# A change to a kernel

A Trainium2 kernel in raw Bass. Each change is traced through the code before it is run; then its result is given, and at the end why.

## The inputs

From the reference program:

~~~python
kernel_name = 'mk_adj_resnorm_d2_adj_r2_4374d4'
_drawn_inputs = setup_inputs
def setup_inputs(seed: int=0):
    np.random.seed(seed)
    _w = jnp.asarray
    def _rec_inputs():
        import jax
        import jax.numpy as jnp
        _gk = jax.random.key(seed)
        x = 7.22e-05 + 1 * jax.random.normal(jax.random.fold_in(_gk, 1), (1354, 512), jnp.float32)
        _a = jax.random.bernoulli(jax.random.fold_in(_gk, 2), 0.0118168, (1354, 1354))
        _a = jnp.logical_or(_a, jnp.eye(1354, dtype=bool))
        _af = _a.astype(jnp.float32)
        _af = _af * jax.random.uniform(jax.random.fold_in(_gk, 3), (1354, 1354), jnp.float32, 0.05, 1)
        adj = _af
        return (x, adj)
    x, adj = _rec_inputs()
    def _L0_gnn_setup():
        import jax, jax.numpy as jnp
        import numpy as np
        N = 4096
        IN_FEATURES = 512
        OUT_FEATURES = 512
        key = jax.random.key(seed)
        k_x, k_adj, k_w, k_b = jax.random.split(key, 4)
        x = jax.random.normal(k_x, (N, IN_FEATURES), dtype=jnp.float32)
        adj = jax.random.uniform(k_adj, (N, N), dtype=jnp.float32)
        stdv = 1.0 / np.sqrt(OUT_FEATURES)
        weight = jax.random.uniform(k_w, (IN_FEATURES, OUT_FEATURES), dtype=jnp.float32, minval=-stdv, maxval=stdv)
        bias = jax.random.uniform(k_b, (OUT_FEATURES,), dtype=jnp.float32, minval=-stdv, maxval=stdv)
        return {'x': x, 'adj': adj, 'weight': weight, 'bias': bias}
    _L0_gnn_all = _L0_gnn_setup()
    _L0_gnn_in = {k: v for k, v in _L0_gnn_all.items() if k in ('weight', 'bias')}
    del _L0_gnn_all
    def _L1_gnn_setup():
        import jax, jax.numpy as jnp
        import numpy as np
        N = 4096
        D = 512
        def adjacent_mat(adj):
            adj = adj + jnp.eye(adj.shape[0], dtype=adj.dtype)
            deg = jnp.sum(adj, axis=1)
            dinv = jnp.where(deg > 0, deg ** (-0.5), 0.0).astype(adj.dtype)
            return dinv[:, None] * adj * dinv[None, :]
        key = jax.random.key(seed)
        k1, k2 = jax.random.split(key)
        x = jax.random.normal(k1, (N, D), dtype=jnp.float32)
        Coefficient2 = 1e-08 * jnp.ones((N, N), dtype=jnp.float32)
        A = jax.random.uniform(k2, (N, N), dtype=jnp.float32)
        return {'x': x, 'Coefficient2': Coefficient2, 'A': A}
    _L1_gnn_all = _L1_gnn_setup()
    _L1_gnn_in = {k: v for k, v in _L1_gnn_all.items() if k in ()}
    del _L1_gnn_all
    return {'x': x, 'adj': adj, 'L0_gnn_weight': _L0_gnn_in['weight'], 'L0_gnn_bias': _L0_gnn_in['bias']}
def setup_inputs(seed=0):
    import zlib
    import numpy as np
    out = dict(_drawn_inputs(seed))
    spreads = {}
    factors = {}
    for name, (base, spread) in spreads.items():
        noise = np.random.default_rng([zlib.crc32(name.encode()), seed]).standard_normal(out[name].shape)
        drawn = base * np.exp(spread * noise) if base else spread * noise
        out[name] = jnp.asarray(drawn.astype(out[name].dtype))
    for name, factor in factors.items():
        out[name] = (out[name] * factor).astype(out[name].dtype)
    return out
~~~

## The kernel

This version passes the check below. Lines that stand in the diff are not repeated here, as marked.

~~~python
from contextlib import ExitStack
import numpy as np
import concourse.bass as bass
# ... lines 4 to 15 stand in the diff
    first = start + head
    with eng.Fori(0, (stop - tail - first) // 2) as t:
        for k0 in (first, first + 1):
            step(t * 2 + k0, t + k0 // 2, k0 % 2)
    for k in range(stop - tail, stop):
# ... lines 21 to 31 stand in the diff
        def sb(name, shape, dt=F32):
            return ctx.enter_context(nc.sbuf_tensor(name, shape, dt))
        def sem(name):
            return ctx.enter_context(nc.semaphore(name))
        raw = [sb(f"raw{i}", [P, SW]) for i in range(2)]
        high = [sb(f"high{i}", [P, SW], F32R) for i in range(2)]
        low = [sb(f"low{i}", [P, SW], F32R) for i in range(2)]
        s_high = sb("s_high", [P, NB, D], F32R)
# ... lines 40 to 76 stand in the diff
        high_ready = sem("high_ready")
        low_ready = sem("low_ready")
        step_done = sem("step_done")
# ... lines 80 to 103 stand in the diff
        @block.sync
        def _(sp):
# ... lines 106 to 148 stand in the diff
                pool.tensor_tensor(residual[par][:, :], residual[par][:, :], bias_sb[:, :],
                                   ALU.add).then_inc(residual_ready, 1)
            def add_adj(k, half, kpar):
# ... lines 152 to 168 stand in the diff
                pool.wait_ge(low_ready, NB * LAP + k - 1)
                pool.tensor_tensor(raw[par][:, :].rearrange("p (j c) -> p j c", c=P),
# ... lines 171 to 183 stand in the diff
                eng.wait_ge(lap_scaled, k + 1)
            else:
                eng.wait_ge(raw_loaded[par], (half + 1 + loads_before(phase, par)) * 16)
        def two_on(phase, k, half, kpar):
            if isinstance(k, int) and k + 2 >= NB:
                k = k + 2 - NB
                return phase + 1, k, k // 2, k % 2
            return phase, k + 2, half + 1, kpar
        @block.scalar
        def _(act):
            def split_high(phase, k, half, kpar):
                par = (NB * phase + kpar) % 2
                width = D if phase == XW else SW
                wait_raw(act, phase, k, half, kpar)
                act.activation(high[par][:, 0:width], raw[par][:, 0:width],
                               ACT.Copy).then_inc(high_ready, 1)
            split_high(XW, 0, 0, 0)
            for kb in range(KB):
# ... lines 202 to 359 stand in the diff
                def step(k, half, kpar):
                    s = k + NB * phase
                    par = (NB * phase + kpar) % 2
                    pe.wait_ge(low_ready, s + 1)
                    before = phase - 1 if known(k, 0, 2) else phase
                    if before in (XW, LAP):
                        pe.wait_ge(mover_low, s - 1)
# ... lines 367 to 383 stand in the diff
    import concourse.bacc as bacc
    from concourse.bass_utils import run_bass_kernel_spmd
# ... lines 386 to 409 stand in the diff
~~~

## The check

Each version is built for the chip and then run in the instruction-level simulator with its race detector on. The run must end, and the outputs must be finite and agree with the reference within bounds. A version can fail by a data race, a semaphore race, a deadlock, NaN or inf, wrong values, a read of memory that it has not written, or a refusal by the build. The simulator fills memory that was never written with NaN and refuses most reads of bytes that still belong to an earlier tile. The race detector takes semaphore waits and drains, with what follows from them, as order. Queue order serves between TensorE's matmuls and transposes, except in the row-tile case below; on another engine it does not order a compute instruction's write after an earlier compute instruction's read, whatever the distance. It also counts as data races, when nothing orders them, two engines on one PSUM bank and 32-partition quadrant, reads included; two matmuls from different row tiles of one tiling mode into one bank and quadrant; and two Pool instructions in which different Q7 cores both read or both write the same 16 partitions, the cores being counted from each operand's start partition. A wait on an engine's compute instruction covers its earlier compute instructions. Most reads of SBUF or PSUM bytes last written under another tensor's name are refused, padding included.

## Change 1, to the kernel above

~~~diff
--- before.py
+++ after.py
@@ -4,12 +4,21 @@
 from concourse import mybir
 F32 = mybir.dt.float32
 F32R = mybir.dt.float32r
+BF16 = mybir.dt.bfloat16
 ALU = mybir.AluOpType
 ACT = mybir.ActivationFunctionType
 AX = mybir.AxisListType
 P = 128
+Q = 32
+FROM, SPARE = 2 * Q, 3 * Q
 XW, AS, LAP, AZ = range(4)
 EPS = 1e-5
+WARMING = 9
+def layout_of_last_block(rows):
+    twice = P - rows
+    once = rows - twice
+    assert 0 < twice <= FROM and 0 < once <= Q
+    return twice, once
 def steps(eng, start, stop, head, tail, step):
     for k in range(start, start + head):
         step(k, k // 2, k % 2)
@@ -21,11 +30,13 @@
         step(k, k // 2, k % 2)
 def known(k, low, high):
     return isinstance(k, int) and low <= k < high
-def gcn_resnorm(nc, x_rows, x_strips, w, bias, adj_strips, adjt_strips, out):
+def gcn_resnorm(nc, n_rows, x_rows, x_strips, w, bias, adj_strips, adjt_strips, diagonals, masks, out):
     NB, _, D = x_rows.shape
     KB = D // P
     SW = NB * P
-    assert NB % 2 == 1 and NB >= 5
+    LAST = NB - 1
+    TWICE, ONCE = layout_of_last_block(n_rows - LAST * P)
+    assert NB % 2 == 1 and NB >= 9 and KB * D <= 2 * SW
     def loads_before(phase, par):
         return sum(1 for s in range(NB * phase) if s % 2 == par and s // NB != LAP)
     with ExitStack() as ctx:
@@ -40,37 +51,46 @@
         s_low = sb("s_low", [P, NB, D], F32R)
         x1_high = sb("x1_high", [P, NB, D], F32R)
         x1_low = sb("x1_low", [P, NB, D], F32R)
-        w_raw = sb("w_raw", [P, KB, D])
+        x1_last = sb("x1_last", [P, D])
+        high_last = sb("high_last", [P, D], F32R)
         lap = sb("lap", [P, NB, SW])
-        two_eye = sb("two_eye", [P, P])
-        row_parts = sb("row_parts", [P, NB, NB])
-        deg = sb("deg", [P, NB])
+        w_raw = lap[:, NB - 2:NB, :].rearrange("p a b -> p (a b)")[:, 0:KB * D].rearrange(
+            "p (k n) -> p k n", k=KB)
+        diag_sb = sb("diag_sb", [P, 2, P])
+        mask_sb = sb("mask_sb", [P, 2])
+        first_here, minus_again = mask_sb[:, 0:1], mask_sb[:, 1:2]
+        row_parts = sb("row_parts", [P, NB + 1, NB])
+        deg2 = sb("deg2", [P, NB])
         deg_pos = sb("deg_pos", [P, NB])
-        deg_floor = sb("deg_floor", [P, NB])
+        deg_quarter = sb("deg_quarter", [P, NB])
         deg_root = sb("deg_root", [P, NB])
         deg_recip = sb("deg_recip", [P, NB])
-        deg_square = sb("deg_square", [P, NB])
-        deg_factor = sb("deg_factor", [P, NB])
         deg_fine = sb("deg_fine", [P, NB])
+        deg_inv = sb("deg_inv", [P, NB])
         dinv = sb("dinv", [P, NB])
         half_dinv = sb("half_dinv", [P, NB])
         bias_sb = sb("bias_sb", [P, D])
         residual = [sb(f"residual{i}", [P, D]) for i in range(2)]
         total = sb("total", [P, D])
         normed = [sb(f"normed{i}", [P, D]) for i in range(2)]
+        quarter_eps = sb("quarter_eps", [P, 1])
         stats = sb("stats", [P, 6])
         moments = sb("moments", [P, 2])
-        var_eps = sb("var_eps", [P, 1])
+        var_quarter = sb("var_quarter", [P, 1])
+        std_half = sb("std_half", [P, 1])
+        std_recip = sb("std_recip", [P, 1])
         std = sb("std", [P, 1])
-        rstd0 = sb("rstd0", [P, 1])
-        rstd_sq = sb("rstd_sq", [P, 1])
-        rstd_fac = sb("rstd_fac", [P, 1])
         rstd = sb("rstd", [P, 1])
+        shift = sb("shift", [P, 1])
+        warm = sb("warm", [P, D], BF16)
         acc = [ctx.enter_context(nc.psum_tensor(f"acc{i}", [P, D], F32)) for i in range(2)]
+        warm_bank = ctx.enter_context(nc.psum_tensor("warm_bank", [P, D], F32))
         w_loaded = [sem(f"w_loaded{i}") for i in range(KB)]
         w_high_ready = sem("w_high_ready")
         w_low_ready = sem("w_low_ready")
-        bias_loaded = sem("bias_loaded")
+        constants_loaded = sem("constants_loaded")
+        eps_ready = sem("eps_ready")
+        warm_ready = sem("warm_ready")
         raw_loaded = [sem(f"raw_loaded{i}") for i in range(2)]
         adj_loaded = [sem(f"adj_loaded{i}") for i in range(2)]
         x_loaded = [sem(f"x_loaded{i}") for i in range(2)]
@@ -80,24 +100,28 @@
         bank_read = sem("bank_read")
         mover_high = sem("mover_high")
         mover_low = sem("mover_low")
-        eye_zeroed = sem("eye_zeroed")
-        eye_ready = sem("eye_ready")
+        last_value = sem("last_value")
+        y_ready = sem("y_ready")
         diag_added = sem("diag_added")
         lap_added = sem("lap_added")
         lap_summed = sem("lap_summed")
-        deg_step = sem("deg_step")
-        deg_rooted = sem("deg_rooted")
+        deg2_ready = sem("deg2_ready")
+        deg_quarter_ready = sem("deg_quarter_ready")
+        deg_root_ready = sem("deg_root_ready")
+        deg_recip_ready = sem("deg_recip_ready")
+        deg_fine_ready = sem("deg_fine_ready")
+        deg_inv_ready = sem("deg_inv_ready")
         dinv_ready = sem("dinv_ready")
+        half_dinv_ready = sem("half_dinv_ready")
         lap_scaled = sem("lap_scaled")
         residual_ready = sem("residual_ready")
         stats_ready = sem("stats_ready")
         moments_ready = sem("moments_ready")
-        var_ready = sem("var_ready")
+        std_half_ready = sem("std_half_ready")
+        std_recip_ready = sem("std_recip_ready")
         std_ready = sem("std_ready")
-        rstd0_ready = sem("rstd0_ready")
-        rstd_sq_ready = sem("rstd_sq_ready")
-        rstd_fac_ready = sem("rstd_fac_ready")
         rstd_ready = sem("rstd_ready")
+        shift_ready = sem("shift_ready")
         normed_ready = sem("normed_ready")
         stored = [sem(f"stored{i}") for i in range(2)]
         block = ctx.enter_context(nc.Block())
@@ -106,43 +130,44 @@
             def load_raw(phase, k, kpar, source, width):
                 par = (NB * phase + kpar) % 2
                 sp.dma_start(raw[par][:, 0:width], source[k]).then_inc(raw_loaded[par], 16)
+            def load_adj_strip(k, half, kpar):
+                if not known(k, 0, 2):
+                    sp.wait_ge(adj_loaded[kpar], half * 16)
+                sp.dma_start(lap[:, k, :], adj_strips[k]).then_inc(adj_loaded[kpar], 16)
             load_raw(XW, 0, 0, x_strips, D)
             for kb in range(KB):
                 sp.dma_start(w_raw[:, kb, :], w[:, kb, :]).then_inc(w_loaded[kb], 16)
             load_raw(XW, 1, 1, x_strips, D)
-            sp.dma_start(bias_sb[:, :], bias.to_broadcast([P, D])).then_inc(bias_loaded, 16)
-            for k in range(2):
-                sp.dma_start(residual[(NB * AS + k) % 2][:, :], x_rows[k]).then_inc(
-                    x_loaded[(NB * AS + k) % 2], 16)
-            def load_adj_strip(k, half, kpar):
-                if not known(k, 0, 2):
-                    sp.wait_ge(adj_loaded[kpar], half * 16)
-                sp.dma_start(lap[:, k, :], adj_strips[k]).then_inc(adj_loaded[kpar], 16)
-            load_adj_strip(0, 0, 0)
-            load_adj_strip(1, 0, 1)
             def load_x_strip(k, half, kpar):
                 sp.wait_ge(low_ready, k - 1)
                 load_raw(XW, k, kpar, x_strips, D)
-                load_adj_strip(k, half, kpar)
-            steps(sp, 2, NB, 1, 0, load_x_strip)
+                if known(k, 2, 3):
+                    sp.dma_start(bias_sb[:, :], bias.to_broadcast([P, D])).then_inc(constants_loaded, 16)
+                    sp.dma_start(diag_sb[:, :, :], diagonals).then_inc(constants_loaded, 16)
+                    sp.dma_start(mask_sb[:, :], masks).then_inc(constants_loaded, 16)
+                    for kx in range(2):
+                        par = (NB * AS + kx) % 2
+                        sp.dma_start(residual[par][:, :], x_rows[kx]).then_inc(x_loaded[par], 16)
+                load_adj_strip(k - 2, half - 1, kpar)
+            steps(sp, 2, NB, 3, 0, load_x_strip)
             def load_adjt_strip(k, _half, kpar):
                 sp.wait_ge(low_ready, NB * AS + k - 1)
                 if known(k, 2, 3):
                     sp.wait_ge(lap_added, 1)
                 load_raw(AS, k, kpar, adjt_strips, SW)
+                if known(k, 0, 1):
+                    sp.wait_ge(w_low_ready, KB)
+                if known(k, 1, 3):
+                    load_adj_strip(NB - 3 + k, (NB - 3 + k) // 2, (NB - 3 + k) % 2)
             steps(sp, 0, NB, 3, 0, load_adjt_strip)
-            def load_adj_again(k, _half, kpar):
+            def load_adjt_again(k, _half, kpar):
                 sp.wait_ge(low_ready, NB * AZ + k - 1)
                 load_raw(AZ, k, kpar, adjt_strips, SW)
-            steps(sp, 0, NB, 1, 0, load_adj_again)
+            steps(sp, 0, NB, 1, 0, load_adjt_again)
         @block.gpsimd
         def _(pool):
-            pool.memset(two_eye[:, :], 0.0).then_inc(eye_zeroed, 1)
-            pool.wait_ge(eye_zeroed, 1)
-            pool.affine_select(out=two_eye[:, :], in_=two_eye[:, :], compare_op=ALU.not_equal, fill=2.0,
-                               base=0, pattern=[[-1, P]], channel_multiplier=1).then_inc(eye_ready, 1)
-            pool.wait_ge(eye_ready, 1)
-            pool.wait_ge(bias_loaded, 16)
+            pool.memset(quarter_eps[:, :], EPS / 4).then_inc(eps_ready, 1)
+            pool.wait_ge(constants_loaded, 48)
             def add_bias(k, half, kpar):
                 par = (NB * AS + kpar) % 2
                 pool.wait_ge(x_loaded[par], half * 16 + 16)
@@ -152,17 +177,18 @@
                 par = (NB * AS + kpar) % 2
                 pool.wait_ge(adj_loaded[kpar], half * 16 + 16)
                 diag = lap[:, k, bass.ds(k * P, P)]
-                pool.tensor_tensor(diag, diag, two_eye[:, :], ALU.add).then_inc(diag_added, 1)
+                pool.tensor_tensor(diag, diag, diag_sb[:, 1 if known(k, LAST, NB) else 0, :],
+                                   ALU.add).then_inc(diag_added, 1)
                 pool.wait_ge(diag_added, k + 1)
                 pool.wait_ge(raw_loaded[par], (half + 1 + loads_before(AS, par)) * 16)
                 pool.tensor_tensor(lap[:, k, :], lap[:, k, :], raw[par][:, :],
                                    ALU.add).then_inc(lap_added, 1)
                 if not known(k, 0, 2):
                     add_bias(k - 2, half - 1, kpar)
-            steps(pool, 0, NB, 3, 0, add_adj)
+            steps(pool, 0, NB, 2, 1, add_adj)
             for k in (NB - 2, NB - 1):
                 add_bias(k, k // 2, k % 2)
-            pool.wait_ge(dinv_ready, 1)
+            pool.wait_ge(half_dinv_ready, 1)
             scale = half_dinv[:, :].unsqueeze(2).to_broadcast([P, NB, P])
             def scale_strip(k, _half, kpar):
                 par = (NB * LAP + kpar) % 2
@@ -171,13 +197,13 @@
                                    lap[:, k, :].rearrange("p (j c) -> p j c", c=P),
                                    scale, ALU.mult).then_inc(lap_scaled, 1)
             steps(pool, 0, NB, 1, 0, scale_strip)
+            pool.wait_ge(mover_low, 2 * NB)
             def add_x1(k, _half, kpar):
                 par = (NB * AZ + kpar) % 2
                 pool.wait_ge(bank_read, NB if known(k, 0, 2) else NB + k - 1)
                 pool.tensor_tensor(residual[par][:, :], x1_high[:, k, :].bitcast(F32),
                                    x1_low[:, k, :].bitcast(F32), ALU.add).then_inc(residual_ready, 1)
-            pool.wait_ge(mover_low, 2 * NB)
-            steps(pool, 0, NB, 3, 0, add_x1)
+            steps(pool, 0, NB - 1, 2, 0, add_x1)
         def wait_raw(eng, phase, k, half, kpar):
             par = (NB * phase + kpar) % 2
             if phase == LAP:
@@ -202,158 +228,201 @@
                 act.wait_ge(w_loaded[kb], 16)
                 act.activation(x1_high[:, kb, :], w_raw[:, kb, :], ACT.Copy).then_inc(w_high_ready, 1)
             split_high(XW, 1, 0, 1)
+            act.wait_ge(eps_ready, 1)
             for phase in range(4):
                 def step(k, half, kpar):
                     s = k + NB * phase
                     par = (NB * phase + kpar) % 2
                     after = two_on(phase, k, half, kpar)
+                    is_last = known(k, LAST, NB)
                     act.wait_ge(step_done, s + 1)
-                    if phase == XW:
-                        act.activation(s_high[:, k, :], acc[par][:, :], ACT.Copy).then_inc(mover_high, 1)
-                    if phase == LAP:
-                        act.activation(s_high[:, k, :], acc[par][:, :], ACT.Copy,
-                                       scale=dinv[:, bass.ds(k, 1)]).then_inc(mover_high, 1)
-                    if after[0] < 4:
+                    if phase in (XW, LAP):
+                        scale = dinv[:, bass.ds(k, 1)] if phase == LAP else 1.0
+                        if is_last:
+                            act.activation(total[:, :], acc[par][:, :], ACT.Copy,
+                                           scale=scale).then_inc(last_value, 1)
+                            act.wait_ge(last_value, 1 if phase == XW else 3)
+                            act.activation(high_last[:, :], total[:, :],
+                                           ACT.Copy).then_inc(mover_high, 1)
+                        else:
+                            act.activation(s_high[:, k, :], acc[par][:, :], ACT.Copy,
+                                           scale=scale).then_inc(mover_high, 1)
+                    if after[0] < 4 and not (phase == AS and is_last):
                         split_high(*after)
-                    if phase in (AS, AZ):
-                        run = k + (0 if phase == AS else NB)
-                        act.wait_ge(var_ready, run + 1)
-                        act.activation(std[:, :], var_eps[:, :], ACT.Sqrt).then_inc(std_ready, 1)
-                    if phase == AS:
-                        if not known(k, NB - 2, NB):
-                            act.dma_start(residual[par][:, :], x_rows[k + 2]).then_inc(x_loaded[par], 16)
-                        if known(k, NB - 3, NB - 2):
-                            act.wait_ge(deg_step, 3)
-                            act.activation(deg_root[:, :], deg_floor[:, :],
-                                           ACT.Sqrt).then_inc(deg_rooted, 1)
-                        act.wait_ge(normed_ready, k + 1)
-                        act.activation(x1_high[:, k, :], normed[par][:, :],
-                                       ACT.Copy).then_inc(mover_high, 1)
+                    if phase in (XW, LAP):
+                        return
+                    run = k + (0 if phase == AS else NB)
+                    act.wait_ge(moments_ready, run + 1)
+                    act.activation(std_half[:, :], moments[:, 1:2], ACT.Sqrt, bias=quarter_eps[:, 0:1],
+                                   scale=0.25).then_inc(std_half_ready, 1)
+                    if phase == AS and not known(k, NB - 2, NB):
+                        act.dma_start(residual[par][:, :], x_rows[k + 2]).then_inc(x_loaded[par], 16)
+                    act.wait_ge(shift_ready, run + 1)
+                    if phase == AZ and not known(k, 0, 2):
+                        act.wait_ge(stored[par], half * 16)
+                    whole = x1_last if phase == AS and is_last else normed[par]
+                    act.activation(whole[:, :], total[:, :], ACT.Identity, bias=shift[:, 0:1],
+                                   scale=rstd[:, 0:1]).then_inc(normed_ready, 1)
+                    act.wait_ge(normed_ready, run + 1)
                     if phase == AZ:
-                        act.wait_ge(normed_ready, run + 1)
                         act.dma_start(out[k], normed[par][:, :]).then_inc(stored[par], 16)
-                steps(act, 0, NB, 1, 4 if phase == AS else 2, step)
+                        return
+                    act.activation(high_last[:, :] if is_last else x1_high[:, k, :], whole[:, :],
+                                   ACT.Copy).then_inc(mover_high, 1)
+                    if known(k, NB - 3, NB - 2):
+                        act.wait_ge(deg_quarter_ready, 1)
+                        act.activation(deg_root[:, :], deg_quarter[:, :],
+                                       ACT.Sqrt).then_inc(deg_root_ready, 1)
+                    if is_last:
+                        split_high(*after)
+                head, tail = {XW: (1, 2), AS: (1, 4), LAP: (1, 2), AZ: (3, 2)}[phase]
+                steps(act, 0, NB, head, tail, step)
             for par in range(2):
                 act.wait_ge(stored[par], 16 * len(range((par - NB * AZ) % 2, NB, 2)))
         @block.vector
         def _(dve):
+            dve.memset(warm[:, :], 0.0).then_inc(warm_ready, 1)
             def split_low(phase, k, _half, kpar):
                 par = (NB * phase + kpar) % 2
-                width = D if phase == XW else SW
+                cut = D if phase == XW else LAST * P
                 dve.wait_ge(high_ready, k + NB * phase + 1)
                 if phase == AS and not known(k, 0, 1):
                     dve.wait_ge(lap_added, k + 1)
-                dve.tensor_tensor(low[par][:, 0:width], raw[par][:, 0:width],
-                                  high[par][:, 0:width].bitcast(F32),
-                                  ALU.subtract).then_inc(low_ready, 1)
+                ins = dve.tensor_tensor(low[par][:, 0:cut], raw[par][:, 0:cut],
+                                        high[par][:, 0:cut].bitcast(F32), ALU.subtract)
+                if phase != XW:
+                    dve.tensor_tensor(low[par][0:SPARE, cut:SW], raw[par][0:SPARE, cut:SW],
+                                      high[par][0:SPARE, cut:SW].bitcast(F32), ALU.subtract)
+                    ins = dve.tensor_copy(low[par][SPARE:P, cut:SW], high[par][FROM:SPARE, cut:SW].bitcast(F32))
+                ins.then_inc(low_ready, 1)
             split_low(XW, 0, 0, 0)
             for kb in range(KB):
                 dve.wait_ge(w_high_ready, kb + 1)
                 dve.tensor_tensor(x1_low[:, kb, :], w_raw[:, kb, :], x1_high[:, kb, :].bitcast(F32),
                                   ALU.subtract).then_inc(w_low_ready, 1)
             split_low(XW, 1, 0, 1)
+            def cut_last(movers, whole, n):
+                dve.wait_ge(mover_high, NB * n)
+                dve.scalar_tensor_tensor(out=movers[0][:, LAST, :], in0=high_last[:, :].bitcast(F32),
+                                         scalar=minus_again, in1=whole[:, :], op0=ALU.mult, op1=ALU.add)
+                below = movers[1][0:SPARE, LAST, :]
+                dve.tensor_scalar(below, high_last[0:SPARE, :].bitcast(F32), mask_sb[0:SPARE, 0:1], None,
+                                  ALU.mult).then_inc(y_ready, 1)
+                dve.wait_ge(y_ready, n)
+                dve.scalar_tensor_tensor(out=movers[1][SPARE:P, LAST, :], in0=whole[FROM:SPARE, :],
+                                         scalar=mask_sb[FROM:SPARE, 0:1],
+                                         in1=movers[1][FROM:SPARE, LAST, :].bitcast(F32),
+                                         op0=ALU.mult, op1=ALU.subtract).then_inc(mover_low, 1)
             def sum_rows(k):
                 dve.wait_ge(lap_added, k + 1)
-                dve.tensor_reduce(row_parts[:, k, :], lap[:, k, :].rearrange("p (j c) -> p j c", c=P),
-                                  AX.X, ALU.add).then_inc(lap_summed, 1)
+                strip = lap[:, k, :].rearrange("p (j c) -> p j c", c=P)
+                if not known(k, LAST, NB):
+                    dve.tensor_reduce(row_parts[:, k, :], strip, AX.X, ALU.add).then_inc(lap_summed, 1)
+                    return
+                dve.tensor_reduce(row_parts[:, LAST, :], strip[:, :, 0:TWICE], AX.X, ALU.add)
+                dve.tensor_reduce(row_parts[:, NB, :], strip[:, :, FROM:FROM + ONCE], AX.X,
+                                  ALU.add).then_inc(lap_summed, 1)
             def degrees():
                 dve.wait_ge(lap_summed, NB)
-                dve.tensor_reduce(deg[:, :], row_parts[:, :, :].rearrange("p k j -> p j k"), AX.X,
-                                  ALU.add).then_inc(deg_step, 1)
-                dve.wait_ge(deg_step, 1)
-                dve.tensor_scalar(deg_pos[:, :], deg[:, :], 0.0, None, ALU.is_gt).then_inc(deg_step, 1)
-                dve.tensor_scalar(deg_floor[:, :], deg[:, :], 0.5, 2.0 ** -116, ALU.mult,
-                                  ALU.max).then_inc(deg_step, 1)
-                dve.wait_ge(deg_rooted, 1)
-                dve.reciprocal(deg_recip[:, :], deg_root[:, :]).then_inc(deg_step, 1)
-                dve.wait_ge(deg_step, 4)
-                dve.tensor_tensor(deg_square[:, :], deg_recip[:, :], deg_floor[:, :],
-                                  ALU.mult).then_inc(deg_step, 1)
-                dve.wait_ge(deg_step, 5)
-                dve.tensor_tensor(deg_factor[:, :], deg_square[:, :], deg_recip[:, :],
-                                  ALU.mult).then_inc(deg_step, 1)
-                dve.wait_ge(deg_step, 6)
-                dve.tensor_scalar(deg_fine[:, :], deg_factor[:, :], -0.5, 1.5, ALU.mult,
-                                  ALU.add).then_inc(deg_step, 1)
-                dve.wait_ge(deg_step, 7)
-                dve.tensor_tensor(deg_square[:, :], deg_fine[:, :], deg_recip[:, :],
-                                  ALU.mult).then_inc(deg_step, 1)
-                dve.wait_ge(deg_step, 8)
-                dve.tensor_tensor(dinv[:, :], deg_square[:, :], deg_pos[:, :],
-                                  ALU.mult).then_inc(deg_step, 1)
-                dve.wait_ge(deg_step, 9)
+                dve.tensor_reduce(deg2[:, :], row_parts[:, :, :].rearrange("p k j -> p j k"), AX.X,
+                                  ALU.add).then_inc(deg2_ready, 1)
+                dve.wait_ge(deg2_ready, 1)
+                dve.tensor_scalar(deg_quarter[:, :], deg2[:, :], 0.125, 2.0 ** -116, ALU.mult,
+                                  ALU.max).then_inc(deg_quarter_ready, 1)
+                dve.tensor_scalar(deg_pos[:, :], deg2[:, :], 0.0, None, ALU.is_gt)
+                dve.wait_ge(deg_root_ready, 1)
+                dve.reciprocal(deg_recip[:, :], deg_root[:, :]).then_inc(deg_recip_ready, 1)
+                dve.wait_ge(deg_recip_ready, 1)
+                dve.tensor_tensor(deg_fine[:, :], deg_recip[:, :], deg_quarter[:, :],
+                                  ALU.mult).then_inc(deg_recip_ready, 1)
+                dve.wait_ge(deg_recip_ready, 2)
+                dve.tensor_tensor(deg_inv[:, :], deg_fine[:, :], deg_root[:, :],
+                                  ALU.add).then_inc(deg_fine_ready, 1)
+                dve.wait_ge(deg_fine_ready, 1)
+                dve.reciprocal(deg_fine[:, :], deg_inv[:, :]).then_inc(deg_inv_ready, 1)
+                dve.wait_ge(deg_inv_ready, 1)
+                dve.tensor_tensor(dinv[:, :], deg_fine[:, :], deg_pos[:, :],
+                                  ALU.mult).then_inc(dinv_ready, 1)
+                dve.wait_ge(dinv_ready, 1)
                 dve.tensor_scalar(half_dinv[:, :], dinv[:, :], 0.5, None,
-                                  ALU.mult).then_inc(dinv_ready, 1)
+                                  ALU.mult).then_inc(half_dinv_ready, 1)
             for phase in range(4):
                 def step(k, half, kpar):
                     s = k + NB * phase
                     par = (NB * phase + kpar) % 2
                     after = two_on(phase, k, half, kpar)
-                    last = known(k, NB - 1, NB)
+                    is_last = known(k, LAST, NB)
                     if phase in (XW, LAP):
                         dve.wait_ge(mover_high, s + 1)
-                        if phase == XW:
-                            ins = dve.tensor_tensor(s_low[:, k, :], acc[par][:, :],
-                                                    s_high[:, k, :].bitcast(F32), ALU.subtract)
+                        if is_last:
+                            if phase == XW:
+                                dve.wait_ge(constants_loaded, 48)
+                            cut_last((s_high, s_low), total, phase + 1)
+                        elif phase == XW:
+                            dve.tensor_tensor(s_low[:, k, :], acc[par][:, :], s_high[:, k, :].bitcast(F32),
+                                              ALU.subtract).then_inc(mover_low, 1)
                         else:
-                            ins = dve.scalar_tensor_tensor(out=s_low[:, k, :], in0=acc[par][:, :],
-                                                           scalar=dinv[:, bass.ds(k, 1)],
-                                                           in1=s_high[:, k, :].bitcast(F32),
-                                                           op0=ALU.mult, op1=ALU.subtract)
-                        ins.then_inc(mover_low, 1)
+                            dve.scalar_tensor_tensor(out=s_low[:, k, :], in0=acc[par][:, :],
+                                                     scalar=dinv[:, bass.ds(k, 1)],
+                                                     in1=s_high[:, k, :].bitcast(F32), op0=ALU.mult,
+                                                     op1=ALU.subtract).then_inc(mover_low, 1)
                         split_low(*after)
                         return
                     run = k + (0 if phase == AS else NB)
                     dve.wait_ge(step_done, s + 1)
                     dve.wait_ge(residual_ready, run + 1)
+                    if phase == AS and known(k, 0, 1):
+                        dve.wait_ge(mover_low, NB)
                     if phase == AZ:
                         dve.wait_ge(normed_ready, run)
-                    dve.tensor_tensor(total[:, :], acc[par][:, :], residual[par][:, :],
+                        if known(k, 0, 1):
+                            dve.wait_ge(mover_low, NB * AZ)
+                    added = x1_last if phase == AZ and is_last else residual[par]
+                    dve.tensor_tensor(total[:, :], acc[par][:, :], added[:, :],
                                       ALU.add).then_inc(bank_read, 1)
                     dve.wait_ge(bank_read, run + 1)
                     dve.bn_stats(stats[:, :], total[:, :]).then_inc(stats_ready, 1)
                     dve.wait_ge(stats_ready, run + 1)
-                    if after[0] < 4 and not last:
+                    if after[0] < 4 and not is_last:
                         split_low(*after)
                     dve.bn_aggr(moments[:, :], stats[:, :]).then_inc(moments_ready, 1)
                     dve.wait_ge(moments_ready, run + 1)
-                    dve.tensor_scalar(var_eps[:, :], moments[:, 1:2], EPS, None,
-                                      ALU.add).then_inc(var_ready, 1)
+                    dve.tensor_scalar(var_quarter[:, :], moments[:, 1:2], 0.25, EPS / 4, ALU.mult, ALU.add)
+                    dve.wait_ge(std_half_ready, run + 1)
+                    dve.reciprocal(std_recip[:, :], std_half[:, :]).then_inc(std_recip_ready, 1)
+                    dve.wait_ge(std_recip_ready, run + 1)
+                    dve.scalar_tensor_tensor(out=std[:, :], in0=var_quarter[:, :], scalar=std_recip[:, 0:1],
+                                             in1=std_half[:, :], op0=ALU.mult,
+                                             op1=ALU.add).then_inc(std_ready, 1)
                     dve.wait_ge(std_ready, run + 1)
-                    dve.reciprocal(rstd0[:, :], std[:, :]).then_inc(rstd0_ready, 1)
-                    dve.wait_ge(rstd0_ready, run + 1)
-                    dve.scalar_tensor_tensor(out=rstd_sq[:, :], in0=var_eps[:, :], scalar=rstd0[:, 0:1],
-                                             in1=rstd0[:, :], op0=ALU.mult,
-                                             op1=ALU.mult).then_inc(rstd_sq_ready, 1)
-                    dve.wait_ge(rstd_sq_ready, run + 1)
-                    dve.tensor_scalar(rstd_fac[:, :], rstd_sq[:, :], -0.5, 1.5, ALU.mult,
-                                      ALU.add).then_inc(rstd_fac_ready, 1)
-                    dve.wait_ge(rstd_fac_ready, run + 1)
-                    dve.tensor_tensor(rstd[:, :], rstd_fac[:, :], rstd0[:, :],
-                                      ALU.mult).then_inc(rstd_ready, 1)
+                    dve.reciprocal(rstd[:, :], std[:, :]).then_inc(rstd_ready, 1)
                     dve.wait_ge(rstd_ready, run + 1)
-                    if phase == AZ and not known(k, 0, 2):
-                        dve.wait_ge(stored[par], half * 16)
-                    dve.tensor_scalar(normed[par][:, :], total[:, :], moments[:, 0:1], rstd[:, 0:1],
-                                      ALU.subtract, ALU.mult).then_inc(normed_ready, 1)
-                    if phase == AS:
-                        if known(k, 0, 1):
-                            sum_rows(0)
-                            sum_rows(1)
-                        if not known(k, NB - 2, NB):
-                            sum_rows(k + 2)
-                        if known(k, NB - 3, NB - 2):
-                            degrees()
+                    dve.tensor_scalar(shift[:, :], moments[:, 0:1], rstd[:, 0:1], -1.0, ALU.mult,
+                                      ALU.mult).then_inc(shift_ready, 1)
+                    if phase == AZ:
+                        return
+                    if known(k, 0, 1):
+                        sum_rows(0)
+                        sum_rows(1)
+                    if not known(k, NB - 2, NB):
+                        sum_rows(k + 2)
+                    if known(k, NB - 3, NB - 2):
+                        degrees()
+                    if is_last:
+                        cut_last((x1_high, x1_low), x1_last, phase + 1)
+                        split_low(*after)
+                    else:
                         dve.wait_ge(mover_high, s + 1)
                         dve.tensor_tensor(x1_low[:, k, :], normed[par][:, :],
                                           x1_high[:, k, :].bitcast(F32),
                                           ALU.subtract).then_inc(mover_low, 1)
-                    if after[0] < 4 and last:
-                        split_low(*after)
-                head, tail = {XW: (1, 2), AS: (1, 4), LAP: (1, 2), AZ: (3, 2)}[phase]
+                head, tail = {XW: (1, 2), AS: (1, 4), LAP: (1, 2), AZ: (1, 2)}[phase]
                 steps(dve, 0, NB, head, tail, step)
         @block.tensor
         def _(pe):
+            pe.wait_ge(warm_ready, 1)
+            for i in range(WARMING):
+                pe.matmul(warm_bank[:, :], warm[:, 0:P], warm[:, :], start=True, stop=True)
             for phase in range(4):
                 movers = (x1_high, x1_low) if phase in (XW, LAP) else (s_high, s_low)
                 inner = KB if phase == XW else NB
@@ -367,17 +436,19 @@
                     elif before in (AS, AZ):
                         pe.wait_ge(bank_read, s - 1 - NB * (before + 1) // 2)
                     for j in range(inner):
-                        if phase == XW and known(k, 0, 1):
-                            pe.wait_ge(w_low_ready, j + 1)
-                        if phase != XW and known(k, 0, 1):
-                            pe.wait_ge(mover_low, NB * (phase - 1) + j + 1)
+                        if known(k, 0, 1):
+                            if phase == XW:
+                                pe.wait_ge(w_low_ready, j + 1)
+                            else:
+                                pe.wait_ge(mover_low, NB * (phase - 1) + j + 1)
                         cols = slice(j * P, (j + 1) * P)
-                        pe.matmul(acc[par][:, :], high[par][:, cols], movers[0][:, j, :],
-                                  start=(j == 0), stop=False)
-                        pe.matmul(acc[par][:, :], high[par][:, cols], movers[1][:, j, :],
-                                  start=False, stop=False)
-                        product = pe.matmul(acc[par][:, :], low[par][:, cols], movers[0][:, j, :],
-                                            start=False, stop=(j == inner - 1))
+                        parts = [(high, movers[0]), (high, movers[1]), (low, movers[0])]
+                        if phase != XW and j == LAST:
+                            parts = [(high, movers[0]), (low, movers[1])]
+                        for strip, mover in parts:
+                            product = pe.matmul(acc[par][:, :], strip[par][:, cols], mover[:, j, :],
+                                                start=(j == 0 and mover is movers[0] and strip is high),
+                                                stop=(j == inner - 1 and strip is low))
                     product.then_inc(step_done, 1)
                 steps(pe, 0, NB, 3, 0, step)
 def kernel(x, adj, L0_gnn_weight, L0_gnn_bias):
@@ -386,24 +457,31 @@
     x, adj, w, bias = (np.asarray(a) for a in (x, adj, L0_gnn_weight, L0_gnn_bias))
     n, d = x.shape
     nb, kb = -(-n // P), d // P
-    x_pad = np.zeros((nb * P, d), x.dtype)
-    x_pad[:n] = x
-    adj_pad = np.zeros((nb * P, nb * P), adj.dtype)
-    adj_pad[:n, :n] = adj
-    rows = adj_pad.reshape(nb, P, nb, P)
+    start = (nb - 1) * P
+    twice, once = layout_of_last_block(n - start)
+    again = [p for p in range(P) if p >= FROM + once or twice <= p < FROM]
+    row = np.arange(nb * P)
+    row[start + FROM:start + FROM + once] = np.arange(start + twice, n)
+    row[[start + p for p in again]] = np.arange(start, start + twice)
+    last = row[start:]
+    is_again = np.isin(np.arange(P), again)
+    rows = adj[row][:, row].reshape(nb, P, nb, P)
     arrays = {
-        "x_rows": x_pad.reshape(nb, P, d),
-        "x_strips": x_pad.reshape(nb, P, kb, P).transpose(0, 3, 2, 1).reshape(nb, P, kb * P),
+        "x_rows": x[row].reshape(nb, P, d),
+        "x_strips": x[row].reshape(nb, P, kb, P).transpose(0, 3, 2, 1).reshape(nb, P, kb * P),
         "w": w.reshape(kb, P, d).transpose(1, 0, 2),
         "bias": bias.reshape(1, d),
         "adj_strips": rows.transpose(2, 1, 0, 3).reshape(nb, P, nb * P),
         "adjt_strips": rows.transpose(0, 3, 2, 1).reshape(nb, P, nb * P),
+        "diagonals": 2 * np.stack([np.eye(P), last[:, None] == last[None, :]], 1).astype(np.float32),
+        "masks": np.stack([~is_again, -1 * is_again], 1).astype(np.float32),
     }
     arrays = {name: np.ascontiguousarray(a) for name, a in arrays.items()}
     nc = bacc.Bacc("TRN2", target_bir_lowering=False, num_devices=1)
     args = [nc.dram_tensor(name, a.shape, mybir.dt.from_np(a.dtype), kind="ExternalInput").ap()
             for name, a in arrays.items()]
     out = nc.dram_tensor("out", (nb, P, d), F32, kind="ExternalOutput").ap()
-    gcn_resnorm(nc, *args, out)
+    gcn_resnorm(nc, n, *args, out)
     result = run_bass_kernel_spmd(nc, [arrays], core_ids=[0])
-    return result.results[0]["out"].reshape(nb * P, d)[:n]
+    got = result.results[0]["out"].reshape(nb * P, d)
+    return np.concatenate([got[:start + twice], got[start + FROM:start + FROM + once]])
~~~

### Trace

1. Hunks in order.
- Constants: `BF16`, `Q`, `FROM`=64, `SPARE`=96, `layout_of_last_block`.
- Signature: adds `n_rows`, `diagonals`, `masks`.
- Buffers: new `x1_last`, `high_last`, `diag_sb`, `mask_sb`, `warm`, PSUM `warm_bank`; `w_raw` becomes a view of `lap[:, NB-2:NB, :]`; `row_parts` gains a row.
- Semaphores: new ones include `constants_loaded`, `eps_ready`, `last_value`, `y_ready`; several degree and std ones are renamed.
- SP: adj strips shifted by two; strips 9 and 10 loaded in AS.
- Pool: `quarter_eps` memset; diagonal from `diag_sb`; loop heads and tails changed.
- ACT: last-block path through `total` and `high_last`; normalising moved here.
- DVE: `cut_last`, split `split_low`, new degree and std chains.
- PE: warm-up matmuls; two products instead of three at `j == LAST`.
- Host: rows duplicated instead of zero padding.

2. Numbers. n=1354 gives NB=11, LAST=10, start=1280 and 74 rows in the last block, so TWICE=54 and ONCE=20. `again` holds p=54..63 and 84..127, which is 10+44=54 entries and matches `np.arange(start, start + twice)`. KB\*D=2048 and 2\*SW=2816, so the assert holds.

3. Does the two-product last block equal the three-product sum? `movers[0]` is S_high on first rows and `whole - high_last`, that is S_low, on repeated rows. With `high` this gives high·S_high for all rows and high·S_low for the 54. `movers[1][0:96]` is S_high on first rows and 0 on repeats; with `low` it gives low·S_high. Partitions 96..127 of `low` hold `high[64:96]`, and `movers[1][96:128]` holds masked `whole[64:96]` minus S_high, which is S_low for the 20 once-rows. All terms are present once.

4. Are the partition offsets legal? The last STT reads `whole[64:96]`, the scalar `mask_sb[64:96]` and `movers[1][64:96]`, all starting in quadrant 2, and writes quadrant 3. The Trainium skill's VectorE page warns about two SBUF inputs starting in different quadrants; these do not differ. The 96-partition operations start at 0.

5. Does `w_raw` collide with adj strips in `lap`? XW loads strips k-2 for k=2..10, so 0..8. Strips 9 and 10 load at AS k=1 and 2, after `sp.wait_ge(w_low_ready, KB)`. Each `w_low_ready` follows DVE's read and its wait on `w_high_ready`, which covers ACT's read. The counts fit: strip 9 waits `adj_loaded[1]` ≥ 64 after strips 1, 3, 5, 7; strip 10 waits `adj_loaded[0]` ≥ 80 after 0, 2, 4, 6, 8. Both tensors are one name.

6. Loop shapes: SP XW takes k=2,3,4 as head, then 5..10 (six). Pool add takes 0,1, then 2..9, then the static tail 10, so `known(k, LAST, NB)` picks diagonal 1. ACT and DVE XW and LAP run head 1, eight in the loop, tail 9 and 10, so `is_last` is true exactly once per phase.

7. Is `total` safe between ACT and DVE in XW? ACT at k=10 writes `total`, and `last_value` goes from 0 to 1. The line `act.wait_ge(last_value, 1 if phase == XW else 3)` asks for 1, which is met. `high_last` is written and `mover_high` reaches 11. DVE's `cut_last` waits `NB * n`=11 and then `constants_loaded` is already 48. `y_ready` reaches 1, wanted 1. `mover_low` reaches 11. DVE at AS k=0 waits `mover_low` 11 before overwriting `total`. PE never reads `total`.

8. AS, first trip. DVE writes `total` and stats; `moments_ready` 1 lets ACT write `std_half` with bias `quarter_eps` (Pool wrote it; `eps_ready` was waited on). DVE's `var_quarter` has no increment, but the wait on `std_recip_ready`, a later DVE instruction, covers it. `shift_ready` 1 lets ACT write `normed`, then `x1_high`. DVE waits `mover_high` 12 before `x1_low`, and this also protects `rstd`, `shift` and `total` from the next trip. A middle trip repeats this.

9. AS, k=8 to 10: could the degrees chain block? DVE's `sum_rows(10)` needs `lap_added` 11. SP's load of AS strip 10 needs `low_ready` 20, given by `split_low` at DVE step k=6. Pool then adds. `deg_quarter_ready` releases ACT at its k=8, `deg_root_ready` releases DVE. In turn `deg_recip_ready` 1 and 2, `deg_fine_ready`, `deg_inv_ready` and `dinv_ready` are each raised by the instruction just before their wait. ACT at k=9 then waits `lap_scaled` 1 for LAP strip 0, which Pool supplies after `add_bias(10)`, whose rows ACT loaded at k=8. This proceeds.

10. AS, last trip. ACT writes `x1_last` and increments `normed_ready`, not `last_value`; it waits `normed_ready` 11. `cut_last(..., phase + 1)` waits `mover_high` 22 and `y_ready` 2, both met.

11. LAP, last trip: what value has `last_value` when its wait comes? The increment is `.then_inc(last_value, 1)` inside `if phase in (XW, LAP)` and `if is_last`. It ran once in XW (value 1) and runs once in LAP (value 2). The wait is then for 3. Is there a third increment? The name appears only at the sem declaration, this increment and this wait. The semaphore is new in this change, so no unchanged, unprinted line can name it. AS returns no increment, as step 10 found. The wait at 3 therefore cannot pass.

12. What follows. ACT stops before writing `high_last`, so `mover_high` stays at 32. DVE at LAP k=10 waits `mover_high` s+1=33 and stops. `mover_low` stays at 32, so Pool's `mover_low, 2 * NB` (22) passes, but PE at AZ step 0, j=10 waits `NB * 2 + 10 + 1`=33 and stops. Nothing else raises either semaphore.

13. Remaining places, briefly. Space: `lap` 61952, four mover buffers 90112, the six strips 33792, the row-wide buffers 16384, `diag_sb` and `warm` 2048, small ones about 1 KB, roughly 205300 bytes against about 208 KiB usable; removing the separate `w_raw` more than pays for the additions. `warm_bank` is a third bank, written by PE only, after `warm_ready`. `split_low`'s three writes share one increment on the last, which covers the earlier two. Rewriting `high_last` in AS follows `moments_ready`, hence XW's `cut_last`.

14. Weighing. Steps 3 to 9 found no race or illegal operand on the way to LAP. The wait on `last_value` for 3, with only two increments in the program, is met on every schedule and cannot be satisfied. The forecast is a hang in ACT at the last LAP step, with DVE and PE stuck behind it.

Verdict before the run: it deadlocks (chance of passing: 2 in 100).

### Result

The version deadlocked.

~~~text
DeadlockException: Deadlock detected!
simulate(): machine quiescent with 11 timeline(s) still parked — deadlock:
  The program has branches, so an instruction said to be still to come may never run.
  Core 0: ACT is stuck at I-631 (Activation, kernel.py:245): last_value (Sem121) is 2 and must be >= 3. Everything found on this core that adds to it has run; ACT I-629 (Activation, kernel.py:242) is the last in program order.
  Core 0: SP is stuck at I-2021 (FusedRegOps, just before kernel.py:132): low_ready (Sem116) is 34 and must be >= 35. DVE I-1172 (TensorCopy, kernel.py:296) would add 1, but comes 6 instructions after I-1164, where DVE is stuck; 3 more instructions would add to it.
  Core 0: DVE is stuck at I-1164 (EventSemaphore, just before kernel.py:306): mover_high (Sem119) is 32 and must be >= 33. ACT I-631 (Activation, kernel.py:245) would add 1, but ACT is stuck at it.
  Core 0: PE is stuck at I-1839 (Matmult, kernel.py:449): mover_low (Sem120) is 32 and must be >= 33. DVE I-1168 (TensorScalarPtr, kernel.py:312) would add 1, but comes 3 instructions after I-1164, where DVE is stuck.
  Core 0: PL is stuck at I-2035 (FusedRegOps, just before kernel
~~~

## Trying a fix

Step 11 found it: ACT I-631 waits `last_value` >= 3 while Sem121 is 2 and I-629 is its final increment. SP, DVE and PE queue behind it; the PL line is cut. The wait must be 2. A like slip follows: `residual_ready` reaches 21, and DVE's last AZ step wants 22.

~~~diff
--- before.py
+++ after.py
@@ -242,5 +242,5 @@
                             act.activation(total[:, :], acc[par][:, :], ACT.Copy,
                                            scale=scale).then_inc(last_value, 1)
-                            act.wait_ge(last_value, 1 if phase == XW else 3)
+                            act.wait_ge(last_value, 1 if phase == XW else 2)
                             act.activation(high_last[:, :], total[:, :],
                                            ACT.Copy).then_inc(mover_high, 1)
@@ -371,5 +371,6 @@
                     run = k + (0 if phase == AS else NB)
                     dve.wait_ge(step_done, s + 1)
-                    dve.wait_ge(residual_ready, run + 1)
+                    if not (phase == AZ and is_last):
+                        dve.wait_ge(residual_ready, run + 1)
                     if phase == AS and known(k, 0, 1):
                         dve.wait_ge(mover_low, NB)
~~~

The LAP increment now meets its wait of 2, and `mover_high` reaches 33. `add_bias` raises `residual_ready` 11 times and `add_x1`, stopping at `NB - 1`, ten times, so 22 was unreachable. The last AZ step reads `x1_last` instead, already ordered by DVE's AS wait on `mover_high` 22, so skipping that wait loses no needed order. The remaining AZ counts agree; a fault in that phase, which has not run to its end, is the main risk. Chance of passing: 90 in 100.

The patched version passed the check.

The pass confirms both counts together: the wait for 2 is met, and the last AZ step runs without a 22nd `residual_ready`. Neither hunk was tested alone, so the need for the second rests on the count; the patched version was not run on a chip. The patch cures the fault, adds no order and gives up no part of the change.

## Why change 1 failed

The rule is from the code: a wait for at least a count is met only if the increments in the whole program reach it. Before the change neither count could fall short. ACT wrote `s_high` straight from `acc` after `step_done`, with no `last_value` between, and `steps(pool, 0, NB, 3, 0, add_x1)` raised `residual_ready` once for every AZ step that waited on it.

A chip would hang as well, since nothing else raises these semaphores.

The trace in hindsight. Step 11 decided it by counting two increments of `last_value` against a wait for 3, and step 12's values 32 and 33 match the message. The trace missed one later fault: step 6 counted other loops, but no step counted the trips of Pool's shortened `add_x1` against DVE's waits. The patched version has no such wait on the last AZ step. Its pass also bears out, for the check only, the quadrant operands of step 4, the `w_raw` reuse of step 5 and that the buffers of step 13 fit.

To carry over. When a change special-cases the last block or shortens a loop, count every increment of each semaphore over the whole program and compare the total with the largest value any wait asks for. Go on counting the other semaphores after the first shortfall, as here a second one stood behind it.
